# A change to a kernel

A Trainium2 kernel in raw Bass. Each change is traced through the code before it is run; then its result is given, and at the end why.

## The inputs

From the reference program:

~~~python
kernel_name = 'mk_recurrent_d1_jaxref_r4_50f541'
~~~

The reference program's inputs, by name, type and shape:

~~~text
L0_attn_hidden_states: float32 [1, 2048, 1024]
L0_attn_W_in: float32 [4096, 1024]
L0_attn_conv_w: float32 [2048, 4]
L0_attn_conv_b: float32 [2048]
L0_attn_W_x: float32 [96, 2048]
L0_attn_W_dt: float32 [2048, 64]
L0_attn_b_dt: float32 [2048]
L0_attn_A_log: float32 [2048, 16]
L0_attn_D: float32 [2048]
L0_attn_W_out: float32 [1024, 2048]
L0_ffn_gate_q: int32 [2752, 1024]
L0_ffn_gate_scale: float32 [2752]
L0_ffn_gate_A: float32 [1024, 32]
L0_ffn_gate_B: float32 [32, 2752]
L0_ffn_up_q: int32 [2752, 1024]
L0_ffn_up_scale: float32 [2752]
L0_ffn_up_A: float32 [1024, 32]
L0_ffn_up_B: float32 [32, 2752]
L0_ffn_down_q: int32 [1024, 2752]
L0_ffn_down_scale: float32 [1024]
L0_ffn_down_A: float32 [2752, 32]
L0_ffn_down_B: float32 [32, 1024]
~~~

## The kernel

This version passes the check below. Parts that the changes do not touch are left out, as marked.

~~~python
from contextlib import ExitStack
import concourse.bass as bass
from concourse import mybir
F32 = mybir.dt.float32
F16 = mybir.dt.float16
I32 = mybir.dt.int32
ALU = mybir.AluOpType
ACT = mybir.ActivationFunctionType
AX = mybir.AxisListType
P = 128
L, H, DI, N, R, K, I, LR = 2048, 1024, 2048, 16, 64, 4, 2752, 32
T = 512
C = L // T
TT = L // P
TPC = T // P
HK = H // P
DT = DI // P
J = 4
G = DT // J
IT = -(-I // P)
IPAD = IT * P
S3 = R + 2 * N
WS = 256.0
Q_ZERO, Q_STEP, LR_SCALE = 7.5, 0.005, 0.02
UNITS = C
LEAD = 1
SEMAPHORES = (
# ... lines 28 to 32 left out
    "s_scu s_lg s_lu s_ex s_sg s_h s_hi s_lo s_hs0 s_hs1 z_in z_sc z_hi z_lo z_mm z_ex z_g z_st0 z_st1 c_in q_cv c_st "
    "d_raw d_up d_al d_bl d_hc0 d_hc1 d_pa d_hah d_hal d_pd d_sc d_lr d_ex d_f d_fs0 d_fs1 w_sc w_hi w_lo "
    "x_ld0 x_ld1 x_ld2 x_ld3 o_y0 o_y1 o_mm o_fx0 o_fx1 o_fx2 o_fx3 o_r o_out o_st0 o_st1 o_st2 o_st3 e_y e_gate e_lo "
).split()
RING = 4
# ... lines 38 to 44 stand in the diff
DOWN0 = FF_END + 2
HALVES = 2 * TT
DOWN_CUTS = (0, 25, 50, 75, 88)
OUT_TILES = TT - TPC
OUT0 = DOWN0 + 4 * TT + 2
BACK_AT = tuple(3 + 4 * j for j in range(J))
ADDS = TPC - 1
# ... lines 52 to 58 stand in the diff
                 u_s, gs_s, dt_s, du_s, w_s, da_s, bt_s, h_s, y_s, b_s, dw_s, wo_s, f_s):
    whole = ExitStack()
    with whole:
        def sb(stack, name, shape, dt=F32):
            return stack.enter_context(nc.sbuf_tensor(name, shape, dt))
        def pb(stack, name, shape, dt=F32):
            return stack.enter_context(nc.psum_tensor(name, shape, dt))
        semaphores = {name: whole.enter_context(nc.semaphore(name)) for name in SEMAPHORES}
        sem = semaphores.__getitem__
# ... lines 68 to 70 left out
        with nc.Block() as block:
            @block.gpsimd
            def _(pool):
                start_semaphores(pool, 0)
            @block.scalar
            def _(act):
                start_semaphores(act, 1)
            @block.vector
            def _(v):
                start_semaphores(v, 2)
            @block.sync
            def _(sp):
                start_semaphores(sp, 3)
        ident = sb(whole, "ident", [P, P])
        aneg = sb(whole, "aneg", [P, DT, N])
# ... lines 86 to 88 left out
        dtb, dub = dd[:, :, 0, :, :], dd[:, :, 1, :, :]
        bb = sb(whole, "bb", [P, N // 2, T])
        work = sb(whole, "work", [P, 7168])
        xx = sb(whole, "xx", [P, C, 2, HK, T], F16)
        xa_all = sb(whole, "xa", [P, 2, L], F16)
        xa = xa_all[0:3 * LR, :, :]
        def region(base, first, shape, dt=F32):
            size = 1
            for a in shape:
                size *= a
            words = size if dt != F16 else size // 2
            view = base[:, first:first + words]
            if dt != F32:
                view = view.bitcast(dt)
            if len(shape) == 2:
                view = view.rearrange("p (a b) -> p a b", b=shape[1])
            elif len(shape) == 3:
                view = view.rearrange("p (a b c) -> p a b c", b=shape[1], c=shape[2])
            return view, first + words
        b_t, at = region(work, 0, (2, 2, P), F16)
        wq, w16_at = region(work, at, (2, T), I32)
        w16, ex_at = region(work, w16_at, (2, 2 * HK * P), F16)
        ex, sg_at = region(work, ex_at, (T,))
        wol, _ = region(work, sg_at, (T,), F16)
        hb, hh_at = region(work, sg_at + T, (T,))
        hh, wor_at = region(work, hh_at, (2, 2, T), F16)
# ... lines 115 to 127 stand in the diff
            xn, at = region(flat, 0, (2, H))
            wraw, _ = region(flat, at, (2, HK * P))
            xc, at = region(work, 0, (2, T))
            zero, _ = region(work, at, (T,), F16)
            wx_sb, at = region(work, w16_at, (DT, S3))
            ww_flat, at = region(work, at, (3 * 2 * HK * P,), F16)
            ww = ww_flat.rearrange("p (a b n) -> p a b n", a=3, b=2)
# ... lines 135 to 151 stand in the diff
            stats = sb(st, "stats", [P, TPC, 2, 6])
# ... lines 153 to 166 stand in the diff
            dal, _ = region(last_flat, at, (IT, 3 * LR), F16)
            dah = wd[:, :, :].rearrange("p a n -> p (a n)")[:, 0:IT * 3 * LR].rearrange("p (i r) -> p i r", r=3 * LR)
            wdr = mx[2][:, :, :].rearrange("p j t -> p (j t)")
            braw = dd[:, 1, :, :, :].rearrange("p a j t -> p (a j t)")[0:3 * LR, 0:IPAD]
            btab = ab[:, :, :, :].rearrange("p a j t -> p (a j t)")[0:3 * LR, 0:IPAD].bitcast(F16).rearrange(
# ... lines 172 to 174 left out
            (f_const, f_nv, f_sd, f_xn, f_tp, f_xh, f_xl, f_sc, f_hi, f_lo, f_z, f_mm, f_cv, f_e, f_u, f_wx,
             f_hl, f_hs, f_sm, f_rv, f_rq, f_rm, f_tt, f_ts, f_tl, f_bt, f_pre, f_mx, f_nab, f_ex, f_ln, f_dt, f_a, f_b, f_ap,
             f_bl, f_bs, f_du, f_ru, f_dv) = (sem("f_" + a) for a in (
# ... lines 178 to 181 left out
            f_us = [sem(f"f_us{b}") for b in range(3)]
            def least(eng, s_, count):
                if count > 0:
                    eng.wait_ge(s_, LEAD + count)
# ... lines 186 to 207 left out
            LAST = DT * C
            with nc.Block() as block:
                @block.sync
                def _(sp):
# ... lines 212 to 230 left out
                    def store_dt(c, g):
                        b = (c * G + g) % 3
                        if c < C - 1:
                            sp.wait_ge(f_dt, LEAD + c * G + g + 1)
                        else:
                            sp.wait_ge(f_dv, LEAD + g + 1)
                        sp.dma_start(dt_s[g, c], mx[b][:, :, :]).then_inc(f_ds[b], 16)
# ... lines 238 to 240 left out
                    def load_du(i):
                        g = G - 1 - i
                        if i == 0:
# ... lines 244 to 246 left out
                            for b in range(3):
                                sp.wait_ge(f_us[b], LEAD + 16 * len(range(b, DT, 3)))
# ... lines 249 to 253 left out
                        else:
                            for js in (slice(0, 2), slice(2, 4)):
                                sp.dma_start(reload[0][:, js, :], dt_s[g, 0, :, js, :]).then_inc(s_dt[0], 16)
                                sp.dma_start(reload[1][:, js, :], u_s[g, 0, :, js, :]).then_inc(s_du[0], 16)
                    def store_du(i):
# ... lines 259 to 264 stand in the diff
                    for dst, src in ((ident, ident_in), (wx_sb, wx), (cw, convw), (cb, convb), (bd, bdt), (al, alog),
                                     (dsk, dskip)):
                        sp.dma_start(dst[:], src).then_inc(f_const, 16)
                    for m in range(2):
                        for r in range(3):
                            sp.dma_start(araw.rearrange("p (m k r) -> p m k r", m=2, k=HK)[:, m, :, r * LR:(r + 1) * LR],
                                         lr_a[m]).then_inc(f_a, 16)
                    for r in range(3):
                        sp.dma_start(braw[r * LR:(r + 1) * LR, :], g_b).then_inc(f_b, 16)
# ... lines 274 to 276 left out
                    for u in range(LAST + 2):
# ... lines 278 to 282 left out
                        elif u + 2 < LAST:
                            if u + 2 == DT:
# ... lines 285 to 290 stand in the diff
                            load_x(1)
                        if q == 15 and 1 <= c + 1 < C - 1:
                            load_x(c + 2)
                        if u == 9:
                            sp.wait_ge(f_bl, LEAD + 2)
                            for r in range(3):
                                sp.dma_start(braw[r * LR:(r + 1) * LR, :], u_b).then_inc(f_b, 16)
# ... lines 298 to 321 left out
                        if u == LAST - 2:
                            sp.wait_ge(f_bt, LEAD + 16)
                            sp.wait_ge(f_tp, LEAD + 2 * TT)
                            sp.wait_ge(f_lo, LEAD + DT)
                            for pair in range(4):
# ... lines 327 to 337 stand in the diff
                        sp.wait_ge(f_us[b], LEAD + 16 * len(range(b, LAST, 3)))
                    sp.wait_ge(f_bt, LEAD + 16 * C)
# ... lines 340 to 342 left out
                def _(act):
                    def weight_high(w):
                        act.wait_ge(f_w[w % 2], LEAD + 16 * (w // 2 + 1))
                        act.activation(wraw[:, w % 2, :], wraw[:, w % 2, :], ACT.Copy, scale=WS).then_inc(f_sc, 1)
                        if w >= 3:
                            act.wait_ge(f_mm, LEAD + w - 2)
# ... lines 349 to 385 left out
                    def exp(c, w):
                        k = c * G + w // J
                        act.wait_ge(f_nab, LEAD + c * DT + w + 1)
                        act.activation(ab[:, k % 2, w % J, :], ab[:, k % 2, w % J, :], ACT.Exp, bias=bd[:, w:w + 1],
                                       scale=1.0 / WS                                       ).then_inc(f_ex, 1)
# ... lines 391 to 394 left out
                    def low_high(r):
                        m, c = divmod(r, C)
                        act.wait_ge(f_tp, LEAD + 2 * TT + r + 1)
# ... lines 398 to 403 stand in the diff
                    for h in range(2 * TPC):
                        high(h)
                    for u in range(LAST + 2):
# ... lines 407 to 434 left out
                        if u == 8:
                            act.wait_ge(f_a, LEAD + 112)
                            for m in range(3):
                                act.activation(dah[:, :, m * LR:(m + 1) * LR], dar, ACT.Copy).then_inc(f_ap, 1)
                        if u == 16:
                            act.wait_ge(f_const, LEAD + 144)
                            act.wait_ge(f_bs, LEAD + 64)
                            act.activation(wd[:, 0, :], wdr, ACT.Copy, scale=WS).then_inc(f_ap, 1)
                        if u == 3:
                            act.wait_ge(f_a, LEAD + 96)
                            act.activation(ahi[:, :, :, :].rearrange("p a b c -> p (a b c)"), araw, ACT.Copy
                                           ).then_inc(f_ap, 1)
                        for at, m in ((5, 0), (11, 1)):
                            if u == at:
                                act.wait_ge(f_b, LEAD + 48 * (m + 1))
# ... lines 450 to 472 stand in the diff
                        v.wait_ge(f_x[t // 2], LEAD + 16 * (c + 1))
                        for h in range(2):
                            v.bn_stats(stats[:, t, h, :], xt[:, t, h * 512:(h + 1) * 512]).then_inc(f_nv, 1)
                    def gather(c):
# ... lines 477 to 480 left out
                        v.tensor_scalar(var[:, :, :], mv[:, :, 1:2], 1e-5, None, ALU.add).then_inc(f_nv, 1)
# ... lines 482 to 496 left out
                    def conv(u):
                        c, w = divmod(u, DT)
                        b, src = u % 2, main[u % 3]
# ... lines 500 to 547 left out
                    def negative(c, w):
# ... lines 549 to 561 left out
                        least(v, f_dv, k - 1 - G * (C - 1))
                        v.scalar_tensor_tensor(ab[:, k % 2, w % J, :], mx[k % 3][:, w % J, :], -2.0 if c == C - 1 else -2.0 * WS, pre[:, :],
                                               ALU.mult, ALU.add).then_inc(f_nab, 1)
                    def dt_sum(g):
                        k = (C - 1) * G + g
# ... lines 567 to 572 stand in the diff
                        dst = xa[LR:2 * LR, m, c * T:(c + 1) * T]
                        v.tensor_tensor(dst, xtp[r % 2][LR:2 * LR, :, :].rearrange("p a b -> p (a b)"), dst, ALU.subtract
                                        ).then_inc(f_xl, 1)
# ... lines 576 to 646 left out
                    low_low(3)
                    ssm_out(C - 1)
                    squares(C - 1)
                    rms(C - 1)
                    ts_low(C - 1)
# ... lines 652 to 664 stand in the diff
                        pool.wait_ge(f_hi, LEAD + w + 1)
                        pool.tensor_tensor(ww[:, w % 3, 1, :], wraw[:, w % 2, :], ww[:, w % 3, 0, :], ALU.subtract
                                           ).then_inc(f_lo, 1)
                    def head(k):
                        c, g = divmod(k, G)
# ... lines 670 to 679 left out
                        pool.tensor_tensor(taps[:, 0, :, :], taps[:, 0, :, :], taps[:, 1, :, :], ALU.add).then_inc(f_hl, 1)
                        pool.wait_ge(f_hl, LEAD + 5 * k + 4)
                        pool.tensor_tensor(corr[:, (c + 1) % 2, four, :], taps[:, 0, :, :], taps[:, 2, :, :], ALU.add
                                           ).then_inc(f_hl, 1)
                    def dt_sum(c, g):
                        k = c * G + g
# ... lines 686 to 691 stand in the diff
                        c, q = place(u)
                        if u % J == 0 and J <= u <= LAST - DT:
# ... lines 694 to 698 left out
                        if c == C - 1 and q < 12 and q % 3 == 1:
                            i = q // 3
                            if i < G - 1:
                                pool.wait_ge(f_ru, LEAD + 48 * i + 32)
                            else:
# ... lines 704 to 713 stand in the diff
                        i, half = divmod(h, 2)
                        pe.wait_ge(f_xn, LEAD + i + 1)
                        least(pe, f_xl, h - 1)
                        for k in range(4):
                            mm = pe.transpose(xtp[h % 2][:, k, :], xn[:, i % 2, (4 * half + k) * P:(4 * half + k + 1) * P],
                                              ident[:, :])
                        mm.then_inc(f_tp, 1)
                    def unit(u):
# ... lines 722 to 729 left out
                        for k in range(HK):
                            for part, side in ((0, 0), (0, 1), (1, 0)):
                                mm = pe.matmul(main[u % 3][:, :], ww[:, u % 3, part, k * P:(k + 1) * P], xx[:, c, side, k, :],
                                               start=(k == 0 and part + side == 0), stop=(k == HK - 1 and part == 1))
                        mm.then_inc(f_mm, 1)
                    def w_x(u):
# ... lines 736 to 740 left out
                        for t in range(TPC):
                            mm = pe.matmul(ssm[:, t * S3:(t + 1) * S3], ub[:, u % 3, t * P:(t + 1) * P], wx_sb[:, w, :],
                                           start=False, stop=False, skip_group_check=True)
                        mm.then_inc(f_wx, 1)
                    def turn_sm(c):
                        pe.wait_ge(f_rm, LEAD + 4 * c + 3)
                        misc_free(pe, (DT + 2) * c)
                        for t in range(TPC):
                            mm = pe.transpose(misc[0][:, t * P:(t + 1) * P], tsd[:, t, :], ident[:, :])
                        mm.then_inc(f_tt, 1)
                        misc_free(pe, (DT + 2) * c + 1)
                        for t in range(TPC):
                            mm = pe.transpose(misc[1][0:N, t * P:(t + 1) * P], sm[:, t, R:R + N], ident[:, :])
# ... lines 754 to 764 left out
                    def low_rank(r, a, b):
                        m, c = divmod(r, C)
                        if a == 0:
                            if r < 2:
# ... lines 769 to 775 stand in the diff
                                               start=(k == 0 and z == 0), stop=(k == HK - 1 and z == 2),
# ... lines 777 to 782 stand in the diff
                        turn_x(h)
                    for u in range(LAST + 2):
                        c, q = place(u)
                        if u < LAST:
# ... lines 787 to 799 left out
                        if u in LOW_AT:
                            low_rank(LOW_AT[u], 0, HK)
                    low_rank(4, 0, HK)
# ... lines 803 to 821 stand in the diff
            hc_work, at = region(work, 256, (IT, 2, P), F16)
            db, at = region(work, at, (H,), F16)
            dscale, yc_at = region(work, at, (2, T))
            dbr, at = region(work, yc_at, (H,))
            yc0, _ = region(work, yc_at, (G * J * 2, P), F16)
            yc1, _ = region(work, 256, (G * J * 2, P), F16)
# ... lines 828 to 841 left out
            fb, at = region(xa32, 0, (2, T))
            exd, at = region(xa32, at, (2, T))
            fo, _ = region(xa32, 0, (FX, T))
            xo, _ = region(work, 2304, (FX, T))
            def us_of(step, j):
                return dub[:, 0, j, :] if step == STEPS - 1 else us[:, j % 2, :]
            def gs_of(step, j):
# ... lines 849 to 860 stand in the diff
            d_hc, d_fs = ([sem(f"d_{a}{b}") for b in range(2)] for a in ("hc", "fs"))
            w_sc, w_hi, w_lo = (sem("w_" + a) for a in "sc hi lo".split())
            x_ld = [sem(f"x_ld{b}") for b in range(4)]
            o_y = [sem(f"o_y{b}") for b in range(2)]
            o_fx, o_st = ([sem(f"o_{a}{b}") for b in range(FX)] for a in ("fx", "st"))
            o_mm, o_r, o_out = (sem("o_" + a) for a in "mm r out".split())
            e_y, e_gate, e_lo = (sem("e_" + a) for a in "y gate lo".split())
# ... lines 868 to 914 left out
            with nc.Block() as block:
                @block.sync
                def _(sp):
# ... lines 918 to 992 left out
                    for s in range(SLOTS):
                        step, n = divmod(s, N)
                        if s in WO_AT:
                            w = WO_AT.index(s)
                            i, half = divmod(w, 2)
                            if w == 0:
                                sp.wait_ge(c_st, LEAD + 16 * IT)
                            atleast(sp, w_lo, w)
                            sp.dma_start(wor[:, :], wout[i, :, half * T:(half + 1) * T]).then_inc(c_in, 16)
                        if s % 2 == 1 or s == 0:
                            pair = (s + 9) // 2
# ... lines 1004 to 1015 stand in the diff
                        if s - 2 in DQ_AT:
                            i = DQ_AT.index(s - 2)
                            sp.wait_ge(q_cv, LEAD + i + 1)
                            sp.dma_start(dw_s[i], dqh[:, :]).then_inc(c_st, 16)
                        if s in DQ_AT:
# ... lines 1021 to 1039 left out
                        if k in (UNITS - 6, UNITS - 4):
                            part = (k - UNITS + 6) // 2
# ... lines 1042 to 1058 left out
                        if n == 2 and step + 1 < STEPS:
# ... lines 1060 to 1063 left out
                            for half in range(2):
                                js = slice(half * 2, half * 2 + 2)
                                src = du_s[ng, :, js, :] if nc_ == 0 else u_s[ng, nc_, :, js, :]
# ... lines 1067 to 1137 left out
                def _(act):
                    def exp(s, j):
                        if s >= SLOTS:
                            return
                        step, n = divmod(s, N)
                        if n == 0 and j == 0:
                            act.wait_ge(s_dt[step % 2], LEAD + step // 2 * 32 + 32)
                        atleast(act, s_scan, s * J + j - 1)
                        act.activation(decay[j % 2][:, :], dtb[:, step % 2, j, :], ACT.Exp,
                                       scale=aneg[:, step % G * J + j, n:n + 1]).then_inc(s_dec, 1)
# ... lines 1148 to 1159 left out
                    def gate_high(half, src):
                        w, r = divmod(half, 2)
                        act.wait_ge(z_in, LEAD + max(16 * half + 16, 32))
                        act.activation(src, src, ACT.Copy, scale=WS).then_inc(z_sc, 1)
                        act.wait_ge(z_sc, LEAD + half + 1)
                        atleast(act, z_mm, (w - 1) * C)
                        act.activation(gw[w % 2][:, 0, r * T:(r + 1) * T], src, ACT.Copy).then_inc(z_hi, 1)
                    def high(k):
# ... lines 1168 to 1171 left out
                        act.activation(hh[:, k % 2, 0, :], hb[:, :], ACT.Copy).then_inc(s_hi, 1)
                    def weigh(s):
                        step, n = divmod(s, N)
                        act.wait_ge(s_turn, LEAD + s * TPC + TPC)
                        if n == 0:
                            atleast(act, s_yt, (step - 1) * J)
                        else:
                            atleast(act, s_acc, step * (N - 1) + n - 1)
                        act.activation(ysum[:, step % 2, ADDS, :] if n == 0 else ev[:, :], turned[ADDS % 2][:, :],
                                       ACT.Copy, scale=cT[:, step // G * TPC + ADDS, n:n + 1]).then_inc(s_ev, 1)
# ... lines 1182 to 1189 stand in the diff
                                       ).then_inc(s_gsc, 1)
                    for s in range(SLOTS):
# ... lines 1192 to 1199 stand in the diff
                        if ffn(k):
                            i, p = unit(k)
                            act.wait_ge(s_lg, LEAD + k + 1)
                            act.wait_ge(z_g, LEAD + GATES)
# ... lines 1204 to 1207 left out
                            act.wait_ge(s_gsc, LEAD + 2)
                            act.activation(bank[(2 * k + 2) % 3][:, :], bank[(2 * k + 2) % 3][:, :], ACT.Copy,
                                           scale=gsc[:, 1, i:i + 1]).then_inc(s_scu, 1)
# ... lines 1211 to 1215 left out
                        if s - 1 in WO_AT:
                            w = WO_AT.index(s - 1)
                            act.wait_ge(c_in, LEAD + 16 * IT + 16 * w + 16)
                            act.activation(wor[:, :], wor[:, :], ACT.Copy, scale=WS).then_inc(w_sc, 1)
# ... lines 1220 to 1227 stand in the diff
                        for m in middle:
                            convert(m)
                        if s - 1 in DQ_AT:
                            i = DQ_AT.index(s - 1)
                            act.wait_ge(c_in, LEAD + 16 * i + 16)
                            atleast(act, c_st, 16 * i)
                            act.activation(dqh[:, :], dqr[:, :], ACT.Copy, bias=-Q_ZERO).then_inc(q_cv, 1)
                        if s == DOWN0 + 2:
                            act.wait_ge(d_raw, LEAD + 64)
                        if s == DOWN0 + 3:
                            act.activation(db[0:3 * LR, :], dbr[0:3 * LR, :], ACT.Copy, scale=WS).then_inc(d_up, 1)
# ... lines 1239 to 1246 left out
                        if ffn(k + 1):
# ... lines 1248 to 1250 left out
                            act.activation(bank[(2 * k + 3) % 3][:, :], bank[(2 * k + 3) % 3][:, :], ACT.Copy,
                                           scale=gsc[:, 0, i:i + 1]).then_inc(s_scg, 1)
# ... lines 1253 to 1270 left out
                def _(v):
                    v.memset(carry[:, :, :], 0.0).then_inc(s_carry, 1)
                    v.wait_ge(s_carry, LEAD + 1)
                    def scan(s, j):
# ... lines 1275 to 1281 left out
                    def add_up(s, t):
                        step, n = divmod(s, N)
                        dst = ysum[:, step % 2, t, :]
# ... lines 1285 to 1306 left out
                    def result(z):
                        v.wait_ge(o_mm, LEAD + z + 1)
                        v.wait_ge(o_fx[z % FX], LEAD + z // FX * 32 + 32)
                        v.scalar_tensor_tensor(fo[:, z % FX, :], bank[z % 3][:, :], 0.5 / G_SCALE / WS,
                                               fo[:, z % FX, :], ALU.mult, ALU.mult).then_inc(o_r, 1)
                    for s in range(SLOTS):
# ... lines 1313 to 1316 left out
                        for y in scale_halves(s):
                            v.wait_ge(d_pd, LEAD + y + 1)
                            v.wait_ge(d_up, LEAD + 2)
# ... lines 1320 to 1330 stand in the diff
                        if ffn(k):
                            v.wait_ge(s_ex, LEAD + k + 1)
                            v.scalar_tensor_tensor(ex[:, :], ex[:, :], 1.0, bank[(2 * k + 1) % 3][:, :], ALU.add, ALU.mult
# ... lines 1334 to 1336 left out
                        for y in gate_halves(s):
                            v.wait_ge(d_ex, LEAD + y + 1)
                            atleast(v, d_fs[y % 2], y // 2 * 16)
                            v.scalar_tensor_tensor(fb[:, y % 2, :], exd[:, y % 2, :], 1.0, bank[y % 3][:, :],
                                                   ALU.add, ALU.mult).then_inc(d_f, 1)
# ... lines 1342 to 1370 left out
                    for j in range(J):
# ... lines 1372 to 1374 left out
                        if j:
                            v.wait_ge(s_yhi, LEAD + last * J + j)
                            v.tensor_tensor(y_part(last, 1, j - 1), gs_of(last, j - 1), y_part(last, 0, j - 1),
                                            ALU.subtract).then_inc(e_lo, 1)
                    v.wait_ge(s_yhi, LEAD + last * J + J)
                    v.tensor_tensor(y_part(last, 1, J - 1), gs_of(last, J - 1), y_part(last, 0, J - 1),
                                    ALU.subtract).then_inc(e_lo, 1)
# ... lines 1382 to 1384 left out
                def _(pool):
                    def gate_low(half, src):
                        w, r = divmod(half, 2)
                        pool.wait_ge(z_hi, LEAD + half + 1)
# ... lines 1389 to 1402 stand in the diff
                            atleast(pool, s_carry, e - RING + 2 if e >= RING else 1)
                            if n == 0 and step < G:
                                pool.wait_ge(s_du[step % 2], LEAD + step // 2 * 32 + 32)
                            if n == 0 and step >= G:
                                pool.wait_ge(s_dub, LEAD + (step - G + 1) * J)
                            if e % 2 == 0:
                                pool.wait_ge(s_bb[pair % 4], LEAD + pair // 4 * 16 + 16)
                            pool.tensor_tensor(inj[:, e % RING, :, :], dub[:, step % 2, :, :],
                                               bb[:, e % 8:e % 8 + 1, :].broadcast_to([P, J, T]), ALU.mult
                                               ).then_inc(s_inj, 1)
# ... lines 1413 to 1447 left out
                def _(pe):
                    def turn(s, t):
# ... lines 1450 to 1471 left out
                    def gate_product(u, a, b):
                        w, c = divmod(u, C)
                        if a == 0:
                            atleast(pe, z_g, u - 2)
                        for h in range(a, b):
                            if c == 0 and h % 4 == 0:
                                pe.wait_ge(z_lo, LEAD + 2 * w + h // 4 + 1)
                            for part, side in ((0, 0), (0, 1), (1, 0)):
                                mm = pe.matmul(bank[u % 3][:, :], gw[w % 2][:, part, h * P:(h + 1) * P],
                                               xx[:, c, side, h, :], start=(h == 0 and part + side == 0),
                                               stop=(h == HK - 1 and part == 1), skip_group_check=True)
                        if b == HK:
                            mm.then_inc(z_mm, 1)
# ... lines 1485 to 1503 left out
                    def low_rank(k, half):
                        i, p = unit(k)
                        pe.wait_ge(s_bt[i % 2], LEAD + i // 2 * 16 + 16)
                        pe.wait_ge((s_scg, s_scu)[half], LEAD + k + 1)
                        pe.matmul(bank[(2 * k + half + 1) % 3][:, :], b_t[0:3 * LR, i % 2, half, :],
                                  xa[:, half, p * T:(p + 1) * T], start=False, stop=True, skip_group_check=True
                                  ).then_inc((s_lg, s_lu)[half], 1)
# ... lines 1511 to 1528 left out
                    def down_low(tile, s):
# ... lines 1530 to 1534 left out
                        for i in range(IT):
                            for z, (a, part) in enumerate(((da_hi, 0), (da_hi, 1), (da_lo, 0))):
                                mm = pe.matmul(back[0:3 * LR, 0:P], a[:, i, :], hc[tile % 2][:, i, part, :],
# ... lines 1538 to 1547 left out
                    def out_product(a, b):
                        for m in range(a, b):
# ... lines 1550 to 1560 left out
                            part = (0, 1, 0)[w]
# ... lines 1562 to 1568 left out
                            mm = pe.matmul(bank[z % 3][:, :], y, (wo_hi, wo_hi, wo_lo)[w][:, i, half * T:(half + 1) * T],
                                           start=(i == 0 and w == 0), stop=(i == DT - 1 and w == 2),
                                           skip_group_check=True)
                            if i == DT - 1 and w == 2:
                                mm.then_inc(o_mm, 1)
                    for s in range(SLOTS):
# ... lines 1575 to 1577 left out
                        if tile is not None:
                            a, b = DOWN_CUTS[q], DOWN_CUTS[q + 1]
                            cuts = tuple(a + (b - a) * u // 4 for u in range(5))
# ... lines 1581 to 1588 stand in the diff
                                out_product(cuts[u], cuts[u + 1])
                        if s:
                            turn(s - 1, 0)
# ... lines 1592 to 1655 left out
        win=rows(np.asarray(L0_attn_W_in).reshape(2 * DT, P, HK, P).transpose(0, 3, 2, 1).reshape(2 * DT, P, HK * P),
                 2 * DT + 1),
# ... lines 1658 to 1693 left out
~~~

## The check

Each version is built for the chip and then run in the instruction-level simulator with its race detector on. The run must end, and the outputs must be finite and agree with the reference within bounds. A version can fail by a data race, a semaphore race, a deadlock, NaN or inf, wrong values, a read of memory that it has not written, or a refusal by the build. The simulator fills memory that was never written with NaN and refuses most reads of bytes that still belong to an earlier tile.

## Change 1, to the kernel above

~~~diff
--- before.py
+++ after.py
@@ -38,7 +38,8 @@
 STEPS = C * G
 SLOTS = STEPS * N
 GATES = DT * C
-FF0 = GATES
+EARLY = C
+FF0 = GATES - EARLY
 UNITS = IT * C
 LAST_I = IT - 2
 FF_END = FF0 + UNITS
@@ -52,7 +53,7 @@
 G_SCALE = WS / LR_SCALE
 HA_SLOT = (DOWN0 + 4, DOWN0 + 5) + tuple(DOWN0 + 4 * t for t in range(2, TT))
 FX = 4
-DQ_AT = tuple(5 * i // 2 for i in range(IT))
+DQ_AT = tuple(7 * i // 3 for i in range(IT))
 WO_AT = tuple(FF0 + 11 * w // 4 for w in range(2 * DT))
 def mixer_kernel(nc, x, win, convw, convb, wx, wdt, bdt, alog, dskip, wout, gu_q, g_scale, u_scale,
                  lr_a, g_b, u_b, dq, d_scale, d_a, d_b, ident_in, out,
@@ -115,13 +116,22 @@
         wor, at = region(work, wor_at, (T,))
         woh, ev_at = region(work, at, (T,), F16)
         ev, _ = region(work, ev_at, (T,))
+        xtp0, xtp1, main0, ssm, misc0, main1, main2, misc1 = (pb(whole, name, [P, T]) for name in (
+            "xtp0_turned0", "xtp1_turned1", "main0_decay0", "ssm_decay1", "misc0_back", "main1_bank0", "main2_bank1",
+            "misc1_bank2"))
+        decay = (main0, ssm)
+        bank = (main1, main2, misc1)
         gr, _ = region(work, w16_at, (T,))
         gout, _ = region(work, hh_at, (2, T))
+        gr_next = wor
         gw_even, _ = region(work, sg_at, (2, HK * P), F16)
         gw = (gw_even, w16[:, 1, :].rearrange("p (a n) -> p a n", a=2))
         s_dt, s_du = ([sem(f"s_{a}{b}") for b in range(2)] for a in ("dt", "du"))
         s_bb = [sem(f"s_bb{b}") for b in range(4)]
+        z_st = [sem(f"z_st{b}") for b in range(2)]
+        s_dec, s_inj = sem("s_dec"), sem("s_inj")
         z_in, z_sc, z_hi, z_lo, z_mm, z_ex, z_g = (sem("z_" + a) for a in "in sc hi lo mm ex g".split())
+        inj = sb(whole, "inj", [P, RING, J, T])
         with ExitStack() as st:
             xt = dd[:, 0, :, :, :].rearrange("p a j t -> p (a j t)").rearrange("p (t h) -> p t h", h=H)
             flat = bb[:, :, :].rearrange("p n t -> p (n t)")
@@ -135,17 +145,22 @@
             sm, at = region(work, at, (TPC, S3))
             sq, at = region(work, at, (TPC, S3))
             tsd, _ = region(work, at, (TPC, 2 * R))
-            ub = sb(st, "ub", [P, 3, T])
+            inj_flat = inj[:, :, :, :].rearrange("p r j t -> p (r j t)")
+            ub, at = region(inj_flat, 0, (3, T))
+            cw, at = region(inj_flat, at, (DT, K))
+            cb, at = region(inj_flat, at, (DT,))
+            al, at = region(inj_flat, at, (DT, N))
+            wd, at = region(inj_flat, max(at, J * T), (2, DT * P), F16)
+            mx_last, at = region(inj_flat, at, (J, T))
+            btb_all, at = region(inj_flat, at, (2, T))
+            btb = btb_all[0:N, :, :]
+            tsb, _ = region(inj_flat, at, (2, T), F16)
             halo = sb(st, "halo", [P, 2, DT, 2 * K - 2])
             taps = sb(st, "taps", [P, K - 1, J, K - 1])
             corr = sb(st, "corr", [P, 2, DT, K - 1])
             ms = sb(st, "ms", [P, 3, TPC])
-            tsb = sb(st, "tsb", [P, 2, T], F16)
-            btb = sb(st, "btb", [N, 2, T])
-            wd = sb(st, "wd", [P, 2, DT * P], F16)
             bdw = sb(st, "bdw", [P, DT])
             ab = sb(st, "ab", [P, 2, J, T])
-            mx_last = sb(st, "mx_last", [P, J, T])
             mx = (dd[:, 1, 0, :, :], dd[:, 1, 1, :, :], mx_last)
             ahi = sb(st, "ahi", [P, 2, HK, 3 * LR], F16)
             alo = sb(st, "alo", [P, 2, HK, 3 * LR], F16)
@@ -153,14 +168,10 @@
             mv = sb(st, "mv", [P, TPC, 2])
             var = sb(st, "var", [P, TPC, 1])
             rstd = sb(st, "rstd", [P, TPC, 1])
-            al = sb(st, "al", [P, DT, N])
-            cw = sb(st, "cw", [P, DT, K])
-            cb = sb(st, "cb", [P, DT])
             bd = sb(st, "bd", [P, DT])
-            xtp = [pb(st, f"xtp{b}", [P, HK // 2, P]) for b in range(2)]
-            main = [pb(st, f"main{b}", [P, T]) for b in range(3)]
-            ssm = pb(st, "ssm", [P, T])
-            misc = [pb(st, f"misc{b}", [P, T]) for b in range(2)]
+            xtp = [b[:, :].rearrange("p (a b) -> p a b", b=P) for b in (xtp0, xtp1)]
+            main = (main0, main1, main2)
+            misc = (misc0, misc1)
             araw = wd[:, :, :].rearrange("p a n -> p (a n)").bitcast(F32)[:, 0:2 * HK * 3 * LR]
             last_flat = mx[2][:, :, :].rearrange("p j t -> p (j t)")
             dar, at = region(last_flat, 0, (IT, LR))
@@ -259,6 +270,9 @@
                         if i < G - 1:
                             sp.wait_ge(f_du, LEAD + i + 1)
                             sp.dma_start(du_s[G - 1 - i], reload[1]).then_inc(f_ru, 16)
+                    def store_gate(u):
+                        sp.wait_ge(z_g, LEAD + u + 1)
+                        sp.dma_start(gs_s[0, u, :, 0, :], gout[:, u % 2, :]).then_inc(z_st[u % 2], 16)
                     load_x(0)
                     for w in range(2):
                         load_raw(w)
@@ -285,6 +299,10 @@
                                 for b in range(3):
                                     sp.wait_ge(f_ws[b], LEAD + 16 * fresh(DT - 1 - (DT - 1 - b) % 3))
                             reload_w(u + 2)
+                        if u == LAST:
+                            sp.wait_ge(f_mm, LEAD + LAST - 1)
+                            for half in range(2):
+                                sp.dma_start(gout[:, half, :], win[DT, :, half * T:(half + 1) * T]).then_inc(z_in, 16)
                         if u >= 2:
                             store_u(u - 2)
                         if u == 0:
@@ -327,11 +345,18 @@
                                 sp.dma_start(bb[:, 2 * pair:2 * pair + 2, :], bt_s[2 * pair:2 * pair + 2, 0:T].partition_broadcast(P)
                                              ).then_inc(s_bb[pair], 16)
                     sp.wait_ge(f_wx, LEAD + LAST)
-                    for half, dst in enumerate((gr[:, :], gout[:, 0, :])):
-                        sp.dma_start(dst, win[DT, :, half * T:(half + 1) * T]).then_inc(z_in, 16)
+                    sp.wait_ge(z_hi, LEAD + 1)
+                    sp.dma_start(gr[:, :], win[DT + 1, :, 0:T]).then_inc(z_in, 16)
                     store_bt(C - 1)
-                    for g in range(G):
-                        store_dt(C - 1, g)
+                    sp.wait_ge(f_rm, LEAD + 4 * C)
+                    sp.dma_start(gr_next[:, :], win[DT + 1, :, T:2 * T]).then_inc(z_in, 16)
+                    store_dt(C - 1, 0)
+                    store_gate(0)
+                    store_dt(C - 1, 1)
+                    store_dt(C - 1, 2)
+                    store_gate(1)
+                    store_dt(C - 1, 3)
+                    store_gate(2)
                     for b in range(3):
                         sp.wait_ge(f_ds[b], LEAD + 16 * (6, 5, 5)[b])
                     for b in range(3):
@@ -398,6 +423,14 @@
                         act.activation(xa[:, m, c * T:(c + 1) * T],
                                        xtp[r % 2][0:3 * LR, :, :].rearrange("p a b -> p (a b)"), ACT.Copy
                                        ).then_inc(f_xh, 1)
+                    def gate_high(half, src):
+                        act.activation(src, src, ACT.Copy, scale=WS).then_inc(z_sc, 1)
+                        act.wait_ge(z_sc, LEAD + half + 1)
+                        act.activation(gw[half // 2][:, 0, half % 2 * T:(half % 2 + 1) * T], src, ACT.Copy).then_inc(z_hi, 1)
+                    def gate_tanh(u):
+                        act.wait_ge(z_mm, LEAD + u + 1)
+                        least(act, z_g, u)
+                        act.activation(ex[:, :], bank[(u + 1) % 2][:, :], ACT.Tanh, scale=0.5 / WS).then_inc(z_ex, 1)
                     root(0)
                     for w in range(2):
                         weight_high(w)
@@ -450,23 +483,31 @@
                                 act.activation(btab[:, m, :], braw, ACT.Copy, scale=WS).then_inc(f_ap, 1)
                         if u - 1 in LOW_AT:
                             low_high(LOW_AT[u - 1])
+                    act.wait_ge(z_in, LEAD + 32)
+                    gate_high(0, gout[:, 0, :])
                     low_high(3)
+                    gate_high(1, gout[:, 1, :])
                     rms_root(C - 1)
                     turn_ts(C - 1)
                     low_high(4)
                     for w in range(DT):
                         exp(C - 1, w)
+                        if w == 8:
+                            gate_tanh(0)
+                        if w == 13:
+                            gate_tanh(1)
                         if w % J == J - 1:
                             log(C - 1, w // J)
-                        if w == 10:
-                            low_high(5)
-                    low_high(6)
+                        if w in (4, 10):
+                            low_high(5 + w // 8)
                     low_high(7)
-                    act.wait_ge(z_in, LEAD + 32)
-                    for half, src in enumerate((gr[:, :], gout[:, 0, :])):
-                        act.activation(src, src, ACT.Copy, scale=WS).then_inc(z_sc, 1)
-                        act.wait_ge(z_sc, LEAD + half + 1)
-                        act.activation(gw[0][:, 0, half * T:(half + 1) * T], src, ACT.Copy).then_inc(z_hi, 1)
+                    gate_tanh(2)
+                    act.wait_ge(s_dt[0], LEAD + 32)
+                    for j in range(2):
+                        act.activation(decay[j][:, :], dtb[:, 0, j, :], ACT.Exp, scale=aneg[:, j, 0:1]).then_inc(s_dec, 1)
+                    act.wait_ge(z_in, LEAD + 64)
+                    gate_high(2, gr[:, :])
+                    gate_high(3, gr_next[:, :])
                 @block.vector
                 def _(v):
                     def moments(c, t):
@@ -567,6 +608,13 @@
                         v.wait_ge(f_ln, LEAD + k + 1)
                         v.scalar_tensor_tensor(mx[k % 3][:, :, :], mx[k % 3][:, :, :], 1.0 / WS, ab[:, k % 2, :, :],
                                                ALU.mult, ALU.add).then_inc(f_dv, 1)
+                    def gate(u):
+                        v.wait_ge(z_ex, LEAD + u + 1)
+                        if u == 0:
+                            v.wait_ge(z_lo, LEAD + 2)
+                        least(v, z_st[u % 2], u // 2 * 16)
+                        v.scalar_tensor_tensor(gout[:, u % 2, :], ex[:, :], 1.0, bank[(u + 1) % 2][:, :],
+                                               ALU.add, ALU.mult).then_inc(z_g, 1)
                     def low_low(r):
                         m, c = divmod(r, C)
                         v.wait_ge(f_xh, LEAD + 2 * TT + r + 1)
@@ -652,13 +700,17 @@
                     low_low(4)
                     for w in range(DT):
                         negative(C - 1, w)
-                        if w == 12:
-                            low_low(5)
+                        if w in (5, 11):
+                            low_low(5 + w // 8)
+                        if w == 9:
+                            gate(0)
                         if w in (6, 10, 14):
                             dt_sum((w - 6) // 4)
-                    low_low(6)
+                        if w == 14:
+                            gate(1)
                     dt_sum(G - 1)
                     low_low(7)
+                    gate(2)
                 @block.gpsimd
                 def _(pool):
                     def weight_low(w):
@@ -686,6 +738,10 @@
                         pool.wait_ge(f_ln, LEAD + k + 1)
                         pool.tensor_tensor(mx[k % 3][:, :, :], mx[k % 3][:, :, :], ab[:, k % 2, :, :], ALU.add
                                            ).then_inc(f_dt, 1)
+                    def gate_low(half, src):
+                        pool.wait_ge(z_hi, LEAD + half + 1)
+                        to = gw[half // 2][:, :, half % 2 * T:(half % 2 + 1) * T]
+                        pool.tensor_tensor(to[:, 1, :], src, to[:, 0, :], ALU.subtract).then_inc(z_lo, 1)
                     for w in range(2):
                         weight_low(w)
                     for u in range(LAST + 2):
@@ -704,10 +760,18 @@
                                 pool.wait_ge(s_dt[0], LEAD + 32)
                                 pool.wait_ge(s_du[0], LEAD + 32)
                             pool.tensor_tensor(reload[1], reload[0], reload[1], ALU.mult).then_inc(f_du, 1)
-                    for half, src in enumerate((gr[:, :], gout[:, 0, :])):
-                        pool.wait_ge(z_hi, LEAD + half + 1)
-                        pool.tensor_tensor(gw[0][:, 1, half * T:(half + 1) * T], src, gw[0][:, 0, half * T:(half + 1) * T],
-                                           ALU.subtract).then_inc(z_lo, 1)
+                    pool.wait_ge(f_rm, LEAD + 4 * C)
+                    gate_low(0, gout[:, 0, :])
+                    gate_low(1, gout[:, 1, :])
+                    pool.wait_ge(f_du, LEAD + G)
+                    pool.wait_ge(s_bb[0], LEAD + 16)
+                    for b in range(3):
+                        pool.wait_ge(f_us[b], LEAD + 16 * len(range(b, LAST, 3)))
+                    pool.wait_ge(f_wx, LEAD + LAST)
+                    pool.tensor_tensor(inj[:, 0, :, :], dub[:, 0, :, :], bb[:, 0:1, :].broadcast_to([P, J, T]), ALU.mult
+                                       ).then_inc(s_inj, 1)
+                    gate_low(2, gr[:, :])
+                    gate_low(3, gr_next[:, :])
                 @block.tensor
                 def _(pe):
                     def turn_x(h):
@@ -769,7 +833,7 @@
                                 pe.wait_ge(f_xl, LEAD + 2 * TT)
                             else:
                                 pe.wait_ge(f_xl, LEAD + 2 * TT + r - 1)
-                        dst = xtp[r % 2][0:3 * LR, :, :].rearrange("p a b -> p (a b)")
+                        dst = (xtp0, xtp1)[r % 2][0:3 * LR, :]
                         for k in range(a, b):
                             for z, (weight, side) in enumerate(((ahi, 0), (ahi, 1), (alo, 0))):
                                 mm = pe.matmul(dst, weight[:, m, k, :], xx[:, c, side, k, :],
@@ -777,6 +841,17 @@
                                                skip_group_check=True)
                         if b == HK:
                             mm.then_inc(f_tp, 1)
+                    def gate_product(u, h):
+                        if h == 0:
+                            least(pe, z_g, u - 1)
+                        if u == 0 and h % 4 == 0:
+                            pe.wait_ge(z_lo, LEAD + h // 4 + 1)
+                        for part, side in ((0, 0), (0, 1), (1, 0)):
+                            mm = pe.matmul(bank[(u + 1) % 2][:, :], gw[0][:, part, h * P:(h + 1) * P], xx[:, u, side, h, :],
+                                           start=(h == 0 and part + side == 0), stop=(h == HK - 1 and part == 1),
+                                           skip_group_check=True)
+                        if h == HK - 1:
+                            mm.then_inc(z_mm, 1)
                     pe.wait_ge(f_const, LEAD + 112)
                     pe.wait_ge(f_z, LEAD + 1)
                     for h in range(2 * TPC):
@@ -803,19 +878,22 @@
                     turn_sm(C - 1)
                     for w in range(DT):
                         dt_product(C - 1, w)
-                        low_rank(5 + w // HK, w % HK, w % HK + 1)
-                    low_rank(7, 0, HK)
+                        for m in range(5 * w // 2, 5 * (w + 1) // 2):
+                            if m // HK % 2 == 0:
+                                low_rank(5 + m // HK // 2, m % HK, m % HK + 1)
+                            else:
+                                gate_product(m // HK // 2, m % HK)
+                    for u in range(2, EARLY):
+                        for h in range(HK):
+                            gate_product(u, h)
         with ExitStack() as st:
-            inj = sb(st, "inj", [P, RING, J, T])
             ysum = sb(st, "ysum", [P, 2, TPC, T])
             us = sb(st, "us", [P, 2, T])
             gs = sb(st, "gs", [P, 2, T])
             carry = sb(st, "carry", [P, DT, N])
             gsc = sb(st, "gsc", [P, 2, IT])
-            turned = [pb(st, f"turned{t}", [P, T]) for t in range(2)]
-            decay = [pb(st, f"decay{t}", [P, T]) for t in range(2)]
-            back = pb(st, "back", [P, T])
-            bank = [pb(st, f"bank{m}", [P, T]) for m in range(3)]
+            turned = (xtp0, xtp1)
+            back = misc0
             dqr = wq[:, :, :].rearrange("p a t -> p (a t)")
             dqh, _ = region(work, w16_at + T, (H,), F16)
             ha, at = region(work, 0, (P,), F16)
@@ -849,12 +927,11 @@
                 return dtb[:, 0, j, :] if step == STEPS - 1 else gs[:, j % 2, :]
             def y_part(step, part, j):
                 return us_of(step, j).bitcast(F16)[:, part * T:(part + 1) * T]
-            (s_const, s_gsc, s_dec, s_dub, s_inj, s_scan, s_carry, s_turn, s_sum, s_ev, s_acc, s_yt, s_yev, s_gate, s_yhi, s_parts,
+            (s_const, s_gsc, s_dub, s_scan, s_carry, s_turn, s_sum, s_ev, s_acc, s_yt, s_yev, s_gate, s_yhi, s_parts,
              s_u15, s_conv, s_g, s_u, s_scg, s_scu, s_lg, s_lu, s_ex, s_sg, s_h, s_hi, s_lo) = (sem("s_" + a) for a in (
-                "const gsc dec dub inj scan carry turn sum ev acc yt yev gate yhi parts u15 conv g u scg scu lg lu ex sg h hi lo"
+                "const gsc dub scan carry turn sum ev acc yt yev gate yhi parts u15 conv g u scg scu lg lu ex sg h hi lo"
              ).split())
             s_ug, s_ys, s_wq, s_bt, s_hs = ([sem(f"s_{a}{b}") for b in range(2)] for a in "ug ys wq bt hs".split())
-            z_st = [sem(f"z_st{b}") for b in range(2)]
             c_in, q_cv, c_st = (sem(a) for a in "c_in q_cv c_st".split())
             (d_raw, d_up, d_al, d_bl, d_pa, d_hah, d_hal, d_pd, d_sc, d_lr, d_ex, d_f) = (
                 sem("d_" + a) for a in "raw up al bl pa hah hal pd sc lr ex f".split())
@@ -1004,12 +1081,12 @@
                             if pair < STEPS * N // 2:
                                 sp.wait_ge(s_inj, LEAD + 2 * pair - 6)
                                 load_bb(pair)
-                        half = s // 2 + 2
+                        half = (s + EARLY) // 2 + 2
                         if s % 2 == 0 and half < 2 * DT:
                             sp.wait_ge(z_lo, LEAD + half)
                             load_gate(half, gr[:, :])
-                        u = s - 2
-                        if 0 <= u < GATES:
+                        u = s - 2 + EARLY
+                        if EARLY - 1 <= u < GATES:
                             w, c = divmod(u, C)
                             sp.wait_ge(z_g, LEAD + u + 1)
                             sp.dma_start(gs_s[w // J, c, :, w % J, :], gout[:, u % 2, :]).then_inc(z_st[u % 2], 16)
@@ -1182,8 +1259,6 @@
                     def y_high(step, j):
                         act.wait_ge(s_gate, LEAD + step * J + j + 1)
                         act.activation(y_part(step, 0, j), gs_of(step, j), ACT.Copy).then_inc(s_yhi, 1)
-                    exp(0, 0)
-                    exp(0, 1)
                     act.wait_ge(s_const, LEAD + 32)
                     for m in range(2):
                         act.activation(gsc[:, m, :], gsc[:, m, :], ACT.Copy, scale=Q_STEP * G_SCALE
@@ -1192,8 +1267,8 @@
                         step, n = divmod(s, N)
                         k = s - FF0 - 1
                         exp(s, 2)
-                        u = s - 1
-                        if 0 <= u < GATES:
+                        u = s - 1 + EARLY
+                        if EARLY - 1 <= u < GATES:
                             act.wait_ge(z_mm, LEAD + u + 1)
                             atleast(act, z_g, u)
                             act.activation(ex[:, :], bank[u % 3][:, :], ACT.Tanh, scale=0.5 / WS).then_inc(z_ex, 1)
@@ -1220,8 +1295,8 @@
                             act.wait_ge(w_sc, LEAD + w + 1)
                             act.wait_ge(c_st, LEAD + 16 * IT + 32 * w)
                             act.activation(woh[:, :], wor[:, :], ACT.Copy).then_inc(w_hi, 1)
-                        half = (s + 3) // 2
-                        if s % 2 == 1 and 2 <= half < 2 * DT:
+                        half = (s + EARLY + 3) // 2
+                        if s % 2 == 1 and half < 2 * DT:
                             gate_high(half, gr[:, :])
                         exp(s, 3)
                         middle, end = pieces(s)
@@ -1320,11 +1395,9 @@
                             v.tensor_tensor(bank[y % 3][:, :], bank[y % 3][:, :], dscale[:, y % 2, :], ALU.mult
                                             ).then_inc(d_sc, 1)
                         scan(s, 1)
-                        u = s - 1
-                        if 0 <= u < GATES:
+                        u = s - 1 + EARLY
+                        if EARLY - 1 <= u < GATES:
                             v.wait_ge(z_ex, LEAD + u + 1)
-                            if u == 0:
-                                v.wait_ge(z_lo, LEAD + 2)
                             atleast(v, z_st[u % 2], u // 2 * 16)
                             v.scalar_tensor_tensor(gout[:, u % 2, :], ex[:, :], 1.0, bank[u % 3][:, :],
                                                    ALU.add, ALU.mult).then_inc(z_g, 1)
@@ -1389,14 +1462,14 @@
                         pool.tensor_tensor(gw[w % 2][:, 1, r * T:(r + 1) * T], src, gw[w % 2][:, 0, r * T:(r + 1) * T],
                                            ALU.subtract).then_inc(z_lo, 1)
                     for e in range(SLOTS + 6):
-                        half, odd = divmod(e, 2)
-                        if odd == 0 and 2 <= half < 2 * DT:
+                        half, odd = divmod(e + EARLY, 2)
+                        if odd == 0 and EARLY <= half < 2 * DT:
                             gate_low(half, gr[:, :])
                         if e - 4 in WO_AT:
                             w = WO_AT.index(e - 4)
                             pool.wait_ge(w_hi, LEAD + w + 1)
                             pool.tensor_tensor(wol[:, :], wor[:, :], woh[:, :], ALU.subtract).then_inc(w_lo, 1)
-                        if e < SLOTS:
+                        if (0 < e < SLOTS):
                             step, n = divmod(e, N)
                             pair = e // 2
                             atleast(pool, s_turn, (e - RING + 1) * TPC)
@@ -1581,8 +1654,8 @@
                         if s >= OUT0:
                             cuts = tuple(out_cut(s)[0] + 6 * u for u in range(5))
                         def piece(u):
-                            if s < GATES:
-                                gate_product(s, 2 * u, 2 * u + 2)
+                            if s < FF0:
+                                gate_product(s + EARLY, 2 * u, 2 * u + 2)
                             if tile is not None:
                                 down(tile, cuts[u], cuts[u + 1])
                             if s >= OUT0:
~~~

### Trace

**1. Inventory, in diff order.**
- Constants: `FF0` goes from 64 to 60 (`EARLY` = 4); `DQ_AT` becomes `7 * i // 3`.
- Eight PSUM banks become `whole` tensors with aliases; `z_st`, `s_dec`, `s_inj` and `inj` move up; `gr_next = wor`.
- `ub`, `cw`, `cb`, `al`, `wd`, `mx_last`, `btb`, `tsb` become views of `inj`; `xtp`, `main`, `misc` become bank views.
- SP: raw gate weights into `gout`, `gr`, `gr_next`; `store_gate` 0..2.
- Act: four `gate_high`, three `gate_tanh`, two decay exps; low ranks re-placed.
- Vector: three `gate`. Pool: four `gate_low` and injection 0. PE: gate products 0..3.
- Second block: gate indices shifted by 4; exps (0,0), (0,1) and injection 0 dropped.

**2. `inj` layout, in words.** `ub` is 0..1536, `cw` ends at 1600, `cb` at 1616, `al` at 1872. `wd` starts at max(1872, 2048) = 2048 and ends at 4096, `mx_last` at 6144, `btb` at 7168, `tsb` at 7680. `inj` has 8192. Slot 0 (0..2048) therefore covers only `ub`, `cw`, `cb` and `al`.

**3. SBUF space.** The second phase keeps its total, since `inj` was already live there. Printed sizes: ident 512, aneg 1024, bb 16384, work 28672, xx 65536, xa 8192, inj 32768, and dd 32768 by its indexing, 185856 in all. Second-phase extras are ysum 16384, us and gs 8192, carry 1024, gsc 176: 25776. First-phase extras are stats 192, halo 768, taps 144, corr 384, ms 48, bdw 64, ab 16384, ahi and alo 6144, and mv, var, rstd, bd 128: 24256. The first phase is 1520 bytes below a total that fitted before. Lines 86–88, 172–174 and 828–841 are not shown; an allocation there could alter the comparison.

**4. `work` aliases.** `w16_at` = 1280, `ex` = 3328..3840, `gw_even` = 3840..4864, `gout` = 4864..5888, `wor` = 5888..6400, `gr` = 1280..1792, odd `gw` = 2304..3328. In the first phase `wx_sb` is 1280..2816, `ww` slots are 2816..3840, 3840..4864 and 4864..5888, `sm` is 5888..6272, and `sq` follows. So `gout` is exactly slot 2 and even `gw` slot 1, while `ex` lies in slot 0.

**5. Is slot 2 free when `gout` is loaded?** Units run 0..63, and slot 2's last is 62. SP waits `f_mm, LEAD + LAST - 1`, which is 63 units, so 62 has finished. Slot 1's last is 61, also covered, and act writes `gw[0]` only after `z_in, LEAD + 32`. Slot 0's last is 63; `ex` is written after `z_mm`, incremented by a later PE matmul. The Trainium skill's TensorE page says matmuls start and complete in program order.

**6. Do `gr` and `gr_next` overwrite live data?** `gr` follows `f_wx, LEAD + LAST`, so `wx_sb` is finished. `gr_next` covers `sm` and part of `sq`, and `turn_sm` reads `sm[:, t, R:R + N]` after only `4 * c + 3`. The wait `f_rm, LEAD + 4 * C` alone does not order that PE read. However, `store_bt(C - 1)` stands before it on SP; it stores the result of that transpose, so its source must be ready. Its body is left out, so that link rests on its role, with `f_rm` covering the vector readers.

**7. Can `z_in` be met by the wrong DMA?** Act's first wait is 32, from two `gout` loads. The third load waits `z_hi, LEAD + 1`, which follows that wait on act. The next wait is 64, the total of all four. The second block resumes with half 4 and needs 16·4+16 = 80, as the count requires.

**8. PE schedule.** `range(5 * w // 2, 5 * (w + 1) // 2)` gives w=0: 0,1; w=3: 7..9; w=6: 15,16; w=9: 22..24; w=12: 30,31; w=15: 37..39. Forty pieces: low rank 5, gate 0, low rank 6, gate 1, low rank 7, eight each. Low rank 5 ends at w=3, gate 0 at 6, low rank 6 at 9, gate 1 at 12.

**9. Does this deadlock?** `low_high(5)` at w=4 and `low_low(5)` at w=5 follow PE w=3. Low rank 7 starts at w=13 and needs six low-lows, the sixth at w=5. `gate_tanh(0)` after exp 8 needs PE w=6; `gate(0)` sits after negative 9. Exp 9 waits behind the tanh, but the tanh needs nothing later from the vector engine. `gate_tanh(1)` after exp 13 needs `z_g` 1, given at w=9. The chain `gate_low(0)` ← `f_rm` ← `rms_root` has act issuing `gate_high` 0 and 1 first, and these need only SP. No cycle appears.

**10. SP tail.** `store_dt` 0 needs w=6, `store_gate(0)` w=9, `store_dt` 1 w=10, `store_dt` 2 w=14, then `store_gate(1)`. Negative 12 reuses `mx[0]`, whose store is already issued. `gate(2)` needs `z_st[0]` at 16, from `store_gate(0)`. The order is consistent with the vector queue.

**11. Gate PSUM banks.** `(u + 1) % 2` uses banks 1,0,1,0, namely main2 and main1; misc1 is avoided. Products 2 and 3 wait `z_g` 1 and 2, releasing their banks. Prior conv readers are drained: `z_lo` follows act's loop and all of `rms`. Product 3 stays in bank 0, and the second block reads `bank[3 % 3]`, the same bank. Product 4 writes bank 1 after only `z_g` 2, although gate 2 read bank 1. Is that a conflict? Gate 2 is in the vector's earlier block. Program reuse of these allocations requires the blocks to join; the Trainium skill does not say how `Block` joins.

**12. Early decay and injection.** `decay` is main0 and `ssm`; unit 63 and `ssm_out` are finished before act's later exps. The dt tile is awaited by `s_dt[0], LEAD + 32`, as the removed `exp(0, 0)` awaited it. Pool waits `f_du, LEAD + G`, `s_bb[0]`, all three `f_us` and `f_wx`: product ready, B rows landed, every DMA and PE read of `ub` finished. `cw` and `cb` feed the last `ub`, so they are spent too. All operands are SBUF, legal for GpSimd.

**13. Raw `gout` against results.** `gate(0)` waits `z_lo, LEAD + 2`, after Pool has read both raw halves. The `gr_next` half is read by Pool before the block ends; `wor` is next loaded at slot 60.

**14. Second-block indices.** At s=0 act and vector do u=3, PE does 4; SP stores 3 at s=1. `s < FF0` ends at product 63. Act half at s=1 is 4, Pool at e=4 is half 4, SP at s=0 loads half 4 after `z_lo` 4. `gate_high(4)` needs four `z_mm`, already counted. Injection skips e=0, and `s_inj` and `s_dec` carry one and two.

**15. Shifted feed-forward.** `DOWN0` moves 154 to 150, both 2 mod 4, so `back` keeps its phase against `BACK_AT`. The last `DQ_AT` is 49, stored at 51, before `WO_AT[0]` = 60. Gaps are still two or three slots, guarded by `q_cv` and `c_st`. `OUT0` is 216, after step 11 ends at slot 192; the load lines are left out.

**16. Weighing.** No certain fault was found. The riskiest new access is the `inj` slot 0 write over `ub`, closed by `pool.wait_ge(f_us[b], ...)` and `pool.wait_ge(f_wx, LEAD + LAST)`. The remaining doubts are `store_bt` and the unseen slot-timed lines, where a race would be met first. The forecast is a pass.

Verdict before the run: it passes the check (chance of passing: 77 in 100).

### Result

The version passed the check. It also gave the right result on a Trainium2 chip.

## Why change 1 passed

A near version failed with a semaphore race:

~~~text
SemaphoreRace: SP (I-631) increments semaphore 203:z_in from 33 to 49 and is not ordered after Activation (I-1255)'s wait for it >= 33, which can be met by SP (I-622) (incremented it to 17), SP (I-623) (incremented it to 33) and also by SP (I-623) (incremented it to 33) and this update: on hardware the wait may pass after either.
~~~

From that version to this one:

~~~diff
--- before.py
+++ after.py
@@ -346,6 +346,8 @@
                                              ).then_inc(s_bb[pair], 16)
                     sp.wait_ge(f_wx, LEAD + LAST)
+                    sp.wait_ge(z_hi, LEAD + 1)
                     sp.dma_start(gr[:, :], win[DT + 1, :, 0:T]).then_inc(z_in, 16)
                     store_bt(C - 1)
+                    sp.wait_ge(f_rm, LEAD + 4 * C)
                     sp.dma_start(gr_next[:, :], win[DT + 1, :, T:2 * T]).then_inc(z_in, 16)
                     store_dt(C - 1, 0)
~~~

The weakest point is the shared counter `z_in`. Before the loop tail, SP loads raw weights into `gout` twice, taking `z_in` from 1 to 17 and 33. Act then waits `z_in, LEAD + 32`, which is 33. A third load, into `gr`, follows on the same semaphore.

In this version `sp.wait_ge(z_hi, LEAD + 1)` stands before that load. Act first raises `z_hi` inside `gate_high(0, gout[:, 0, :])`, after its wait for 33, so the third increment cannot take part in meeting it. The fourth load may overlap the third, because act next waits for 65, the total of all four. The next `z_in` increment comes after `z_lo` shows all four halves consumed.

The near version lacked this line. Its message names SP I-631 raising `z_in` from 33 to 49, by that count the third load, into `gr`, unordered after Activation I-1255's wait for 33. I-623 and I-631 together could meet that wait without I-622. The rule comes from the message; the Trainium skill's DMA page gives the same hazard for two DMAs in flight on one semaphore. On a chip act could then read a `gout` half before it landed (not run).

The other added line, `f_rm, LEAD + 4 * C`, guards `gr_next`, which overlies `sm` and part of `sq`; the message says nothing of it.

The trace in hindsight. The forecast was right. Step 7 decided it: it asked whether the wrong DMA could meet act's first `z_in` wait and closed that with `z_hi, LEAD + 1`, the very line missing from the near version. Step 16 ranked the `inj` write over `ub` as riskier, while the near run broke at `z_in`.

Recounted and agreeing are the 185856, 25776 and 24256 bytes, the `work` offsets, the forty PE pieces and the shifted indices.

Step 6 rested on the left-out body of `store_bt`, step 11 on how `Block` joins, and step 15 on left-out load lines. The pass shows that the checker found no race there; the message does not explain why. The chip run gave the right result.

To carry over. When a change adds another DMA on a semaphore that an earlier partial-count wait still uses, check that the new increment is ordered after that wait, for example through a signal the waiter raises afterwards, or after the increments that the wait counts.
